# A change to a kernel

A Trainium2 kernel in raw Bass. Each change is traced through the code before it is run; then its result is given, and at the end why.

## The inputs

The reference program's inputs, by name, type and shape:

~~~text
dense_ctx: float32 [512, 16]
ids: int32 [512, 39]
tbl_0: float32 [1000, 16]
tbl_1: float32 [1000, 16]
tbl_2: float32 [1250, 16]
tbl_3: float32 [1000, 16]
tbl_4: float32 [1250, 16]
tbl_5: float32 [12500, 16]
tbl_6: float32 [12500, 16]
tbl_7: float32 [1250, 16]
tbl_8: float32 [125000, 16]
tbl_9: float32 [1000, 16]
tbl_10: float32 [125000, 16]
tbl_11: float32 [12500, 16]
tbl_12: float32 [12500, 16]
tbl_13: float32 [125000, 16]
tbl_14: float32 [1250, 16]
tbl_15: float32 [1000, 16]
tbl_16: float32 [125000, 16]
tbl_17: float32 [1250, 16]
tbl_18: float32 [12500, 16]
tbl_19: float32 [1250, 16]
tbl_20: float32 [125000, 16]
tbl_21: float32 [1000, 16]
tbl_22: float32 [12500, 16]
tbl_23: float32 [125000, 16]
tbl_24: float32 [1000, 16]
tbl_25: float32 [1000, 16]
tbl_26: float32 [12500, 16]
tbl_27: float32 [12500, 16]
tbl_28: float32 [1250, 16]
tbl_29: float32 [12500, 16]
tbl_30: float32 [12500, 16]
tbl_31: float32 [12500, 16]
tbl_32: float32 [125000, 16]
tbl_33: float32 [12500, 16]
tbl_34: float32 [1250, 16]
tbl_35: float32 [125000, 16]
tbl_36: float32 [1000, 16]
tbl_37: float32 [1250, 16]
tbl_38: float32 [12500, 16]
W_top1: float32 [400, 512]
b_top1: float32 [512]
W_top2: float32 [512, 256]
b_top2: float32 [256]
W_top3: float32 [256, 1]
L0_rec_f0: float32 [1521, 128]
L0_rec_f1: float32 [4992, 128]
L0_rec_f2: float32 [4992, 128]
~~~

## The kernel

This version passes the check below.

~~~python
import concourse.bass as bass
from concourse import mybir
from contextlib import ExitStack
B, F0, D, M = 512, 39, 16, 128
CH = 128
NCH = B // CH
TB = 128 // D
TPC = CH // TB
POS = CH * D
FP = F0 + 1
NS = (F0 + 1) // 2
SPT = 3
NK = -(-NS // SPT)
PAIR_ROWS = [F0 * len(range(k, NS, NK)) for k in range(NK)]
FACTOR_START = [-NK * j % F0 for j in range(SPT)]
PER = SPT * F0 + NK - 1
LATE = 7
NG = POS // 512
GT = TPC // NG
GB = CH // NG
GROUPS = [list(range(f, min(f + 4, F0))) for f in range(0, F0, 4)]
NQ = len(GROUPS)
RING = 5
ACT_Q = [0, 2, 3, 5, 6, 8]
DVE_Q = [q for q in range(NQ) if q not in ACT_Q]
NA = len(ACT_Q)
PRODS = 3
GRAM_AFTER = 8
STEPS = [("scale", [1, 0]), ("scale", [4]), ("add", [2, 3]), ("add", [5]), ("scale", [7]),
         ("add", [6]), ("scale", [9]), ("add", [8])]
NSTEPS = len(STEPS)
def step_of(q):
    return next(i for i, (_, used) in enumerate(STEPS) if q in used)
def step_before(i):
    earlier = [n for n in range(i) if STEPS[n][0] == STEPS[i][0]]
    return earlier[-1] + 1 if earlier else 0
EVENTS = [(0, "x0P", NG - 1), (0, "rows", 0), (0, "layer3", 0), (1, "x0T", 0), (1, "mlp1", 0), (2, "mlp2", 0),
          (3, "mlp3", 0), (5, "layer1", 0), (6, "x0P", 0), (9, "layer1", 1), (10, "x0P", 1), (13, "layer1", 2),
          (14, "x0P", 2), (15, "layer1", 3)]
VPAIRS, VPAIRS_AFTER, PPAIRS_AFTER = 3, {3: 0, 7: 1, 11: 2, 13: 3}, {3: 0, 7: 1, 11: 2, 14: 3}
PPAIRS = NK - VPAIRS
GATHERS = [0, 4, 4, 0, 1, 5, 4, 0, 1, 5, 4, 0, 1, 5, 0, 5]
assert sum(GATHERS) == F0
TAIL = ["layer3", "mlp1", "mlp2", "mlp3"]
X0T_USES = D // 4
PROLOGUE = [("x0T", 0)] + [("x0P", g) for g in range(NG - 1)] + [("layer1", g) for g in range(NG)]
def zero(c):
    return isinstance(c, int) and c == 0
PROLOGUE_LAYER1 = D // 4 + NG - 1
def uses_of(what):
    return {"x0T": X0T_USES, "rows": 0}.get(what, 1)
def events(first, last):
    out, n = [], 0
    for tile, what, g in EVENTS:
        if (first and what in TAIL) or (last and what not in TAIL and (what, g) != ("x0P", NG - 1)):
            continue
        out.append((tile, what, g, n))
        n += uses_of(what)
    return out, n
USES = events(False, False)[1]
USES0 = sum(uses_of(what) for what, _ in PROLOGUE)
BASE = USES0 + events(True, False)[1] - USES
assert USES % 2 == 0 and BASE > 0
def layer1_use(c, g):
    if zero(c):
        return (PROLOGUE_LAYER1 + g, 0)
    n = BASE - USES + next(n for _, what, group, n in events(False, False)[0] if (what, group) == ("layer1", g))
    assert n >= 0
    return (n, c)
def bank_of(use):
    return use[0] % 2
def filled(use):
    return use[1] * USES + (use[0] + 1)
def free_before(use):
    return use[1] * (USES // 2) + use[0] // 2
def taken_out(use):
    return use[1] * (USES // 2) + (use[0] // 2 + 1)
def build(nc, t):
    fp32, fp32r, i32, u32 = mybir.dt.float32, mybir.dt.float32r, mybir.dt.int32, mybir.dt.uint32
    ALU, ACT, AX = mybir.AluOpType, mybir.ActivationFunctionType, mybir.AxisListType
    ctx = ExitStack()
    with ctx:
        def sb(name, shape, dt=fp32):
            return ctx.enter_context(nc.sbuf_tensor(name, shape, dt))
        def sem(name):
            return ctx.enter_context(nc.semaphore(name))
        row_ids = sb("row_ids", [CH, 2, F0], i32)
        rows1 = sb("rows1", [CH, F0, D])
        rows = sb("rows", [CH, PER, D])
        x0per = sb("x0per", [PER, CH, D])
        factor = sb("factor", [SPT * F0, 2, 512])
        pairs = sb("pairs", [SPT * F0, 2, NK, 512])
        x0pos = sb("x0pos", [128, TPC, FP])
        x0diag = sb("x0diag", [128, 2, GT, TB, FP])
        x1h = sb("x1h", [M, POS], fp32r)
        x1l = sb("x1l", [M, POS], fp32r)
        w1 = sb("w1", [SPT * F0, NK, M])
        w2h = sb("w2h", [M, F0, M], fp32r)
        w2l = sb("w2l", [M, F0, M], fp32r)
        w3 = sb("w3", [M, F0, M])
        prod = sb("prod", [128, PRODS, 512])
        scaled = sb("scaled", [128, 2, 512])
        added = sb("added", [128, 2, 512])
        both = sb("both", [128, 512])
        x2 = sb("x2", [128, GT, M])
        gram = sb("gram", [M, FP, CH])
        w2raw = gram[:, 0:F0, :]
        periods = rows[:, 0:SPT * F0, :].rearrange("p (j f) d -> p j f d", f=F0)
        EARLY_F, LATE_F = slice(0, F0 - LATE), slice(F0 - LATE, F0)
        w1t = prod[0:SPT * F0, 0:2, :].rearrange("p a n -> p (a n)")[:, 0:NK * M].rearrange("p (k m) -> p k m", m=M)
        sum1 = sb("sum1", [M, NCH, CH])
        sum2 = sb("sum2", [M, CH])
        s3 = sb("s3", [M, CH])
        denseT = sb("denseT", [D, B])
        wt1 = sb("wt1", [128, 3, 512])
        wt1d = sb("wt1d", [D, 512])
        bt1 = sb("bt1", [128, 4])
        wt2 = sb("wt2", [128, 4, 256])
        bt2 = sb("bt2", [128, 2])
        wt3 = sb("wt3", [128, 2])
        h1 = sb("h1", [128, 4, CH])
        h2 = sb("h2", [128, 2, CH])
        y = sb("y", [1, B])
        ident = sb("ident", [128, 128])
        rowmask = sb("rowmask", [128, TB])
        ybank = [ctx.enter_context(nc.psum_tensor(f"ybank{i}", [128, 512], fp32)) for i in range(RING)]
        aux = [ctx.enter_context(nc.psum_tensor(f"aux{i}", [128, 512], fp32)) for i in range(2)]
        gbank = ctx.enter_context(nc.psum_tensor("gbank", [128, 512], fp32))
        w1_in, w2_in, w3_in, top_in = sem("w1_in"), sem("w2_in"), sem("w3_in"), sem("top_in")
        ids_in = sem("ids_in")
        next_ids_in = sem("next_ids_in")
        early_in, late_in = sem("early_in"), sem("late_in")
        rows_copied = sem("rows_copied")
        const_step = sem("const_step")
        w1_step = sem("w1_step")
        x0per_ready = sem("x0per_ready")
        factor_in = [sem("factor_in0"), sem("factor_in1")]
        shifted_in = [[sem(f"shifted_in{p}_{k}") for k in range(NK)] for p in range(2)]
        ppairs_ready = sem("ppairs_ready")
        vpairs_ready = sem("vpairs_ready")
        x0pos_ready = sem("x0pos_ready")
        diag_ready = sem("diag_ready")
        w2h_ready, w2l_ready = sem("w2h_ready"), sem("w2l_ready")
        x1h_ready = sem("x1h_ready")
        x1_ready = sem("x1_ready")
        y_ready = sem("y_ready")
        prod_ready = sem("prod_ready")
        acc_step = sem("acc_step")
        joined = sem("joined")
        folded = sem("folded")
        x2_ready = sem("x2_ready")
        gram_ready = sem("gram_ready")
        gram_drained = sem("gram_drained")
        aux_full = sem("aux_full")
        aux_drained = [sem("aux_drained0"), sem("aux_drained1")]
        out_done = sem("out_done")
        CONSTS = 6
        block = ctx.enter_context(nc.Block())
        def multiplied(c, g, k):
            if zero(c):
                return vpairs_ready, g * NK + k + 1
            if k < VPAIRS:
                return vpairs_ready, c * (NG * VPAIRS) + (NG * (NK - VPAIRS) + g * VPAIRS + k + 1)
            return ppairs_ready, c * (NG * PPAIRS) + ((g - NG) * PPAIRS + k - VPAIRS + 1)
        def slot_count(c, g, dmas):
            return c * (NG // 2 * 16 * dmas) + (g // 2 + 1) * 16 * dmas
        @block.sync
        def _(sp):
            sp.dma_start(row_ids[:, 0, :], t["ids"][0:CH, :]).then_inc(ids_in, 16)
            sp.dma_start(w1[:], t["w1a"]).then_inc(w1_in, 16)
            sp.dma_start(w1t[:, 1:NK, :], t["w1b"][:, 1:NK, :]).then_inc(w1_in, 16)
            sp.dma_start(w1t[F0:, 0, :], t["w1b"][F0:, 0, :]).then_inc(w1_in, 16)
            sp.dma_start(row_ids[:, 1, :], t["ids"][CH:2 * CH, :]).then_inc(next_ids_in, 16)
            def shift(c, g):
                if g == 0:
                    sp.wait_ge(x0per_ready, c + 1)
                if g >= 2:
                    sp.wait_ge(aux_full, filled(layer1_use(c, g - 2)))
                elif not zero(c):
                    sp.wait_ge(x1_ready, c * NG + (g - 1))
                for j, start in enumerate(FACTOR_START):
                    sp.dma_start(factor[j * F0:(j + 1) * F0, g % 2, :],
                                 x0per[start:start + F0, g * GB:(g + 1) * GB, :].rearrange("p b d -> p (b d)")
                                 ).then_inc(factor_in[g % 2], 16)
                for k in range(1, NK):
                    sp.dma_start(pairs[0:PAIR_ROWS[k], g % 2, k, :],
                                 x0per[k:k + PAIR_ROWS[k], g * GB:(g + 1) * GB, :].rearrange("p b d -> p (b d)")
                                 ).then_inc(shifted_in[g % 2][k], 16)
            def next_ids(c):
                sp.wait_ge(rows_copied, c)
                sp.dma_start(row_ids[:, 1, :], t["ids"][bass.ds(c * CH, CH), :]).then_inc(next_ids_in, 16)
            for g in range(NG):
                shift(0, g)
            with sp.Fori(1, NCH - 1) as c:
                for g in range(NG):
                    if g == 0:
                        next_ids(c + 1)
                    shift(c, g)
            for g in range(NG):
                shift(NCH - 1, g)
            last_use = (BASE + events(False, True)[1] + len(TAIL) - 1, NCH - 1)
            sp.wait_ge(aux_drained[bank_of(last_use)], taken_out(last_use))
            sp.dma_start(t["out"].rearrange("b o -> o b"), y[:]).then_inc(out_done, 16)
            sp.wait_ge(out_done, 16)
        @block.gpsimd
        def _(pool):
            def gather(slot, features):
                for f in features:
                    nc.gpsimd.indirect_dma_start(
                        rows1[:, f, :], None, t["tables"][f],
                        bass.IndirectOffsetOnAxis(ap=row_ids[:, slot, f:f + 1].bitcast(u32), axis=0)
                        ).then_inc(early_in if f < F0 - LATE else late_in, 16)
            def multiply_pairs(c, g):
                pool.wait_ge(factor_in[g % 2], slot_count(c, g, SPT))
                for k in range(VPAIRS, NK):
                    n = PAIR_ROWS[k]
                    pool.wait_ge(shifted_in[g % 2][k], slot_count(c, g, 1))
                    nc.gpsimd.tensor_tensor(pairs[0:n, g % 2, k, :], pairs[0:n, g % 2, k, :], factor[0:n, g % 2, :],
                                            ALU.mult).then_inc(ppairs_ready, 1)
            def spread_x0(c, g):
                if not zero(c) or g >= 2:
                    pool.wait_ge(gram_ready, c * TPC + ((g - 1) * GT + TPC))
                pool.wait_ge(x0pos_ready, c * NG + (g + 1))
                for i in range(GT):
                    last = nc.gpsimd.tensor_tensor(
                        x0diag[:, g % 2, i, :, :], x0pos[:, g * GT + i, :].unsqueeze(1).broadcast_to([128, TB, FP]),
                        rowmask[:].unsqueeze(2).broadcast_to([128, TB, FP]), ALU.mult)
                last.then_inc(diag_ready, 1)
            def fold(c, tt):
                slot = tt % 2
                done = c * TPC + tt
                pool.wait_ge(acc_step, c * (TPC * NSTEPS) + (tt + 2) * NSTEPS)
                nc.gpsimd.tensor_tensor(both[:], scaled[:, slot, :], added[:, slot, :], ALU.add).then_inc(joined, 1)
                pool.wait_ge(joined, done + 3)
                nc.gpsimd.tensor_tensor(both[:, 0:256], both[:, 0:256], both[:, 256:512], ALU.add).then_inc(folded, 1)
                pool.wait_ge(folded, done + 1)
                pool.wait_ge(gram_ready, done + (TPC - GT + 1))
                nc.gpsimd.tensor_tensor(x2[:, tt % GT, :], both[:, 0:128], both[:, 128:256],
                                        ALU.add).then_inc(x2_ready, 1)
            pool.sem_inc(joined, 2)
            pool.wait_ge(ids_in, 16)
            gather(0, range(F0))
            nc.gpsimd.memset(ident[:], 0.0).then_inc(const_step, 1)
            nc.gpsimd.memset(rowmask[:], 1.0).then_inc(const_step, 1)
            nc.gpsimd.memset(x0pos[:, :, F0:FP], 1.0).then_inc(const_step, 1)
            pool.wait_ge(const_step, 3)
            nc.gpsimd.affine_select(out=ident[:], in_=ident[:], compare_op=ALU.not_equal, fill=1.0, base=0,
                                    pattern=[[-1, 128]], channel_multiplier=1).then_inc(const_step, 1)
            nc.gpsimd.affine_select(out=rowmask[:], in_=rowmask[:], compare_op=ALU.is_ge, fill=0.0, base=0,
                                    pattern=[[-D, TB]], channel_multiplier=1).then_inc(const_step, 1)
            pool.wait_ge(const_step, 5)
            nc.gpsimd.affine_select(out=rowmask[:], in_=rowmask[:], compare_op=ALU.is_ge, fill=0.0, base=D - 1,
                                    pattern=[[D, TB]], channel_multiplier=-1).then_inc(const_step, 1)
            pool.wait_ge(const_step, CONSTS)
            pool.wait_ge(next_ids_in, 16)
            pool.wait_ge(rows_copied, 1)
            gather(1, range(F0))
            spread_x0(0, 0)
            def chunk(c, gathers, last):
                for tt in range(TPC):
                    g, i = tt // GT, tt % GT
                    if tt == 1 and gathers:
                        pool.wait_ge(next_ids_in, c * 16 + 32)
                        pool.wait_ge(rows_copied, c + 2)
                    fold(c, tt)
                    if i == 0 and g + 1 < NG:
                        spread_x0(c, g + 1)
                    elif i == 0 and not last:
                        spread_x0(c + 1, 0)
                    if tt in PPAIRS_AFTER and not last:
                        multiply_pairs(c + 1, PPAIRS_AFTER[tt])
                    if gathers:
                        gather(1, range(sum(GATHERS[:tt]), sum(GATHERS[:tt + 1])))
            with pool.Fori(0, NCH - 2) as c:
                chunk(c, True, False)
            chunk(NCH - 2, False, False)
            chunk(NCH - 1, False, True)
        @block.tensor
        def _(pe):
            def take_aux(use):
                if not (zero(use[1]) and use[0] < 2):
                    pe.wait_ge(aux_drained[bank_of(use)], free_before(use))
                return aux[bank_of(use)]
            def wait_use(use):
                pe.wait_ge(aux_drained[bank_of(use)], taken_out(use))
            def x0_transposed(c, g, use):
                pe.wait_ge(rows_copied, c + 1)
                for u in range(X0T_USES):
                    bank = take_aux((use[0] + u, use[1]))
                    for j in range(4):
                        last = nc.tensor.transpose(bank[0:PER, j * CH:(j + 1) * CH],
                                                   rows[:, :, 4 * u + j], ident[:])
                    last.then_inc(aux_full, 1)
            def wait_positions(c, use):
                pe.wait_ge(x0per_ready, c + 1)
                pe.wait_ge(aux_drained[bank_of(use)], free_before(use))
            def x0_positions(c, g, use):
                for i in range(GT):
                    tt = g * GT + i
                    last = nc.tensor.transpose(
                        aux[bank_of(use)][:, i * FP:i * FP + F0],
                        x0per[0:F0, tt * TB:(tt + 1) * TB, :].rearrange("p b d -> p (b d)"), ident[0:F0, 0:F0])
                last.then_inc(aux_full, 1)
            def layer1(c, g, use):
                bank = take_aux(use)
                for k, n in enumerate(PAIR_ROWS):
                    pe.wait_ge(*multiplied(c, g, k))
                    last = nc.tensor.matmul(bank[:], w1[0:n, k, :], pairs[0:n, g % 2, k, :],
                                            start=(k == 0), stop=(k == NK - 1))
                last.then_inc(aux_full, 1)
            def gram_product(c, tt):
                g, i = tt // GT, tt % GT
                if i == 0:
                    pe.wait_ge(diag_ready, c * NG + (g + 1))
                pe.wait_ge(x2_ready, c * TPC + (tt + 1))
                pe.wait_ge(gram_drained, c * TPC + (tt + 1))
                nc.tensor.matmul(gbank[:, 0:TB * FP], x2[:, i, :],
                                 x0diag[:, g % 2, i, :, :].rearrange("p r f -> p (r f)"),
                                 start=True, stop=True).then_inc(gram_ready, 1)
            def tile(c, tt):
                if tt % GT == 0:
                    pe.wait_ge(x1_ready, c * NG + (tt // GT + 1))
                for q, feats in enumerate(GROUPS):
                    before, back = (q - RING, 1) if q >= RING else (q - RING + NQ, 0)
                    if before in ACT_Q:
                        pe.wait_ge(prod_ready, c * (TPC * NA) + ((tt + back) * NA + ACT_Q.index(before) + 1))
                    else:
                        pe.wait_ge(acc_step, c * (TPC * NSTEPS) + ((tt + back) * NSTEPS + step_of(before) + 1))
                    n = len(feats) * M
                    out = ybank[q % RING][:, 0:n]
                    pos = slice(tt * 128, (tt + 1) * 128)
                    high = w2h[:, feats[0]:feats[-1] + 1, :].rearrange("p f m -> p (f m)")
                    low = w2l[:, feats[0]:feats[-1] + 1, :].rearrange("p f m -> p (f m)")
                    nc.tensor.matmul(out, x1h[:, pos], high, start=True, stop=False)
                    nc.tensor.matmul(out, x1h[:, pos], low, start=False, stop=False)
                    nc.tensor.matmul(out, x1l[:, pos], high, start=False, stop=True).then_inc(y_ready, 1)
                    if q == GRAM_AFTER and not (zero(c) and tt == 0):
                        gram_product(c, tt - 1)
            def layer3(c, g, use):
                pe.wait_ge(gram_drained, (c + 1) * TPC + 1)
                bank = take_aux(use)
                for f in range(F0):
                    last = nc.tensor.matmul(bank[:, 0:CH], w3[:, f, :], gram[:, f, :],
                                            start=(f == 0), stop=(f == F0 - 1))
                last.then_inc(aux_full, 1)
            def mlp1(c, g, use, before):
                wait_use(before)
                bank = take_aux(use)
                for i in range(4):
                    cols = slice(i * 128, (i + 1) * 128)
                    nc.tensor.matmul(bank[:, cols], wt1[:, 1, cols], sum2[:], start=True, stop=False)
                    nc.tensor.matmul(bank[:, cols], wt1[:, 0, cols],
                                     sum1[:, bass.ds(c, 1), :].rearrange("p c b -> p (c b)"), start=False, stop=False)
                    nc.tensor.matmul(bank[:, cols], wt1[:, 2, cols], s3[:], start=False, stop=False)
                    last = nc.tensor.matmul(bank[:, cols], wt1d[:, cols], denseT[:, bass.ds(c * CH, CH)],
                                            start=False, stop=True)
                last.then_inc(aux_full, 1)
            def mlp2(c, g, use, before):
                wait_use(before)
                bank = take_aux(use)
                for i in range(2):
                    for k in range(4):
                        last = nc.tensor.matmul(bank[:, i * CH:(i + 1) * CH], wt2[:, k, i * 128:(i + 1) * 128],
                                                h1[:, k, :], start=(k == 0), stop=(k == 3))
                last.then_inc(aux_full, 1)
            def mlp3(c, g, use, before):
                wait_use(before)
                bank = take_aux(use)
                for k in range(2):
                    last = nc.tensor.matmul(bank[0:1, 0:CH], wt3[:, k:k + 1], h2[:, k, :],
                                            start=(k == 0), stop=(k == 1))
                last.then_inc(aux_full, 1)
            prep = {"x0T": x0_transposed, "x0P": x0_positions, "layer1": layer1}
            mlp = {"mlp1": mlp1, "mlp2": mlp2, "mlp3": mlp3}
            def keep_busy(matmuls):
                for _ in range(matmuls):
                    nc.tensor.matmul(gbank[:], w1[:, 0, :], w1[:, 0:4, :].rearrange("p k m -> p (k m)"),
                                     start=True, stop=True)
            pe.sem_inc(gram_ready, TPC)
            pe.wait_ge(w1_step, 2)
            pe.wait_ge(early_in, 16 * (F0 - LATE))
            keep_busy(4)
            pe.wait_ge(const_step, CONSTS)
            use = (0, 0)
            for what, g in PROLOGUE:
                if what == "x0P":
                    wait_positions(0, use)
                if (what, g) == ("layer1", 0):
                    keep_busy(3)
                prep[what](0, g, use)
                use = (use[0] + uses_of(what), 0)
            pe.wait_ge(w2h_ready, 1)
            pe.wait_ge(w2l_ready, 1)
            pe.wait_ge(w3_in, 16)
            pe.wait_ge(top_in, 16 * 7)
            def chunk(c, first, last):
                todo, _ = events(first, last)
                base = (USES0, 0) if first else (BASE, c)
                tail_use = None
                for tt in range(TPC):
                    for after, what, g, n in todo:
                        if after == tt and what == "x0P":
                            back = g == NG - 1
                            if not back:
                                wait_positions(c + 1, (base[0] + n - 0, base[1]))
                    tile(c, tt)
                    for after, what, g, n in todo:
                        use = (base[0] + n, base[1])
                        if after != tt or what == "rows":
                            continue
                        if what == "layer3":
                            layer3(c - 1, g, use)
                            tail_use = use
                        elif what in mlp:
                            mlp[what](c - 1, g, use, tail_use)
                            tail_use = use
                        elif what == "x0P" and g == NG - 1:
                            x0_positions(c, g, use)
                        else:
                            prep[what](c + 1, g, use)
            def finish(c):
                use = (BASE + events(False, True)[1], c)
                pe.wait_ge(gram_drained, c * TPC + TPC)
                bank = take_aux(use)
                known = slice(0, CH - TB)
                for f in range(F0):
                    if f == 2 * F0 // 3:
                        gram_product(c, TPC - 1)
                    nc.tensor.matmul(bank[:, known], w3[:, f, :], gram[:, f, known], start=(f == 0), stop=(f == F0 - 1))
                pe.wait_ge(gram_drained, c * TPC + (TPC + 1))
                for f in range(F0):
                    last = nc.tensor.matmul(bank[:, CH - TB:CH], w3[:, f, :], gram[:, f, CH - TB:CH],
                                            start=(f == 0), stop=(f == F0 - 1))
                last.then_inc(aux_full, 1)
                for what in TAIL[1:]:
                    before, use = use, (use[0] + 1, c)
                    mlp[what](c, 0, use, before)
            chunk(0, True, False)
            with pe.Fori(1, NCH - 1) as c:
                chunk(c, False, False)
            chunk(NCH - 1, False, True)
            finish(NCH - 1)
        @block.scalar
        def _(act):
            act.dma_start(w2raw, t["f1"].rearrange("(f g) m -> g f m", g=M)).then_inc(w2_in, 16)
            act.dma_start(w3[:], t["f2"].rearrange("(f g) m -> g f m", g=M)).then_inc(w3_in, 16)
            act.dma_start(wt1[:], t["wt1"][0:384, :].rearrange("(k p) n -> p k n", p=128)).then_inc(top_in, 16)
            act.dma_start(wt1d[:], t["wt1"][384:400, :]).then_inc(top_in, 16)
            act.dma_start(wt2[:], t["wt2"].rearrange("(k p) n -> p k n", p=128)).then_inc(top_in, 16)
            act.dma_start(bt1[:], t["bt1"]).then_inc(top_in, 16)
            act.dma_start(bt2[:], t["bt2"]).then_inc(top_in, 16)
            act.dma_start(wt3[:], t["wt3"]).then_inc(top_in, 16)
            act.dma_start(denseT[:], t["denseT"]).then_inc(top_in, 16)
            act.sem_inc(prod_ready, NA)
            act.sem_inc(gram_drained, 1)
            act.wait_ge(w2_in, 16)
            nc.scalar.copy(w2h[:], w2raw).then_inc(w2h_ready, 1)
            def copy_rows(c, g, use):
                act.wait_ge(early_in, (c + 1) * (16 * (F0 - LATE)))
                for j in range(SPT):
                    nc.scalar.copy(periods[:, j, EARLY_F, :], rows1[:, EARLY_F, :])
                nc.scalar.copy(rows[:, SPT * F0:PER, :], rows1[:, 0:PER - SPT * F0, :])
                act.wait_ge(late_in, (c + 1) * (16 * LATE))
                nc.scalar.copy(periods[:, :, LATE_F, :], rows1[:, LATE_F, :].unsqueeze(1)
                               .broadcast_to([CH, SPT, LATE, D])).then_inc(rows_copied, 1)
            def x0_transposed(c, g, use):
                if isinstance(c, int) and c == 1:
                    act.wait_ge(*multiplied(0, NG - 1, NK - 1))
                elif not isinstance(c, int):
                    act.wait_ge(*multiplied(c - 1, NG - 1, VPAIRS - 1))
                    act.wait_ge(*multiplied(c - 1, NG - 1, NK - 1))
                for u in range(X0T_USES):
                    now = (use[0] + u, use[1])
                    act.wait_ge(aux_full, filled(now))
                    nc.scalar.copy(x0per[:, :, 4 * u:4 * (u + 1)].rearrange("p b d -> p d b"),
                                   aux[bank_of(now)][0:PER, :].rearrange("p (d b) -> p d b", d=4)
                                   ).then_inc(aux_drained[bank_of(now)], 1)
                for now in ((use[0] + X0T_USES - 2, use[1]), (use[0] + X0T_USES - 1, use[1])):
                    act.wait_ge(aux_drained[bank_of(now)], taken_out(now))
                act.sem_inc(x0per_ready, 1)
            def x0_positions(c, g, use):
                if not zero(c):
                    act.wait_ge(x2_ready, c * TPC + ((g + 1) * GT - TPC))
                    act.wait_ge(diag_ready, c * NG + (g + 1 - NG))
                act.wait_ge(aux_full, filled(use))
                nc.scalar.copy(x0pos[:, g * GT:(g + 1) * GT, 0:F0],
                               aux[bank_of(use)][:, 0:GT * FP].rearrange("p (t f) -> p t f", f=FP)[:, :, 0:F0]
                               ).then_inc(aux_drained[bank_of(use)], 1)
                act.wait_ge(aux_drained[bank_of(use)], taken_out(use))
                act.sem_inc(x0pos_ready, 1)
            def layer1(c, g, use):
                act.wait_ge(aux_full, filled(use))
                nc.scalar.copy(x1h[:, 512 * g:512 * (g + 1)], aux[bank_of(use)][:]).then_inc(x1h_ready, 1)
            def gram_out(c, tt):
                act.wait_ge(gram_ready, c * TPC + tt + (TPC + 1))
                col = (TPC - 1) * TB if isinstance(tt, int) and tt < 0 else tt * TB
                nc.scalar.copy(gram[:, :, bass.ds(col, TB)].rearrange("p f r -> p r f"),
                               gbank[:, 0:TB * FP].rearrange("p (r f) -> p r f", f=FP)).then_inc(gram_drained, 1)
            def tile(c, tt, with_gram):
                for i, q in enumerate(ACT_Q):
                    ahead = NSTEPS if i >= PRODS else 0
                    act.wait_ge(acc_step, c * (TPC * NSTEPS) + tt * NSTEPS + (ahead + step_of(ACT_Q[(i - PRODS) % NA]) + 1))
                    act.wait_ge(y_ready, c * (TPC * NQ) + tt * NQ + (q + 1))
                    for j, f in enumerate(GROUPS[q]):
                        last = nc.scalar.activation(prod[:, i % PRODS, j * M:(j + 1) * M],
                                                    ybank[q % RING][:, j * M:(j + 1) * M], ACT.Copy,
                                                    scale=x0pos[:, bass.ds(tt, 1), f:f + 1].rearrange("p t f -> p (t f)"))
                    last.then_inc(prod_ready, 1)
                    if q == GRAM_AFTER and with_gram:
                        gram_out(c, tt - 1)
            def layer3(c, g, use):
                act.wait_ge(aux_full, filled(use))
                nc.scalar.copy(sum2[:], gram[:, F0, :])
                nc.scalar.copy(s3[:], aux[bank_of(use)][:, 0:CH]).then_inc(aux_drained[bank_of(use)], 1)
            def mlp1(c, g, use):
                act.wait_ge(aux_full, filled(use))
                for i in range(4):
                    last = nc.scalar.activation(h1[:, i, :], aux[bank_of(use)][:, i * CH:(i + 1) * CH], ACT.Relu,
                                                bias=bt1[:, i:i + 1])
                last.then_inc(aux_drained[bank_of(use)], 1)
            def mlp2(c, g, use):
                act.wait_ge(aux_full, filled(use))
                for i in range(2):
                    last = nc.scalar.activation(h2[:, i, :], aux[bank_of(use)][:, i * CH:(i + 1) * CH], ACT.Relu,
                                                bias=bt2[:, i:i + 1])
                last.then_inc(aux_drained[bank_of(use)], 1)
            def mlp3(c, g, use):
                act.wait_ge(aux_full, filled(use))
                nc.scalar.copy(y[:, bass.ds(c * CH, CH)],
                               aux[bank_of(use)][0:1, 0:CH]).then_inc(aux_drained[bank_of(use)], 1)
            prep = {"rows": copy_rows, "x0T": x0_transposed, "x0P": x0_positions, "layer1": layer1}
            tail = {"layer3": layer3, "mlp1": mlp1, "mlp2": mlp2, "mlp3": mlp3}
            copy_rows(0, 0, None)
            use = (0, 0)
            for what, g in PROLOGUE:
                prep[what](0, g, use)
                use = (use[0] + uses_of(what), 0)
            act.wait_ge(top_in, 16 * 7)
            def chunk(c, first, last):
                todo, _ = events(first, last)
                base = (USES0, 0) if first else (BASE, c)
                tt = 0
                while tt < TPC:
                    if tt % GT == 0:
                        act.wait_ge(x0pos_ready, c * NG + (tt // GT + 1))
                    stop = min([after for after, *_ in todo if after >= tt] + [(tt // GT + 1) * GT - 1]) + 1
                    if stop - tt == 1 or tt == 0:
                        tile(c, tt, not (first and tt == 0))
                        stop = tt + 1
                    else:
                        with act.Fori(tt, stop) as i:
                            tile(c, i, True)
                    for after, what, g, n in todo:
                        use = (base[0] + n, base[1])
                        if after != stop - 1:
                            continue
                        if what in tail:
                            tail[what](c - 1, g, use)
                        else:
                            prep[what](c if (what, g) == ("x0P", NG - 1) else c + 1, g, use)
                    tt = stop
            def finish(c):
                gram_out(c, TPC - 1)
                use = (BASE + events(False, True)[1], c)
                for what in TAIL:
                    tail[what](c, 0, use)
                    use = (use[0] + 1, c)
            chunk(0, True, False)
            with act.Fori(1, NCH - 1) as c:
                chunk(c, False, False)
            chunk(NCH - 1, False, True)
            finish(NCH - 1)
        @block.vector
        def _(dve):
            dve.sem_inc(acc_step, NSTEPS)
            nc.vector.memset(w1t[0:F0, 0, :], 0.0).then_inc(w1_step, 1)
            dve.wait_ge(w1_step, 1)
            dve.wait_ge(w1_in, 16 * 3)
            nc.vector.tensor_tensor(w1[:], w1[:], w1t[:], ALU.add).then_inc(w1_step, 1)
            dve.wait_ge(w2h_ready, 1)
            nc.vector.tensor_tensor(w2l[:], w2raw, w2h[:].bitcast(fp32), ALU.subtract).then_inc(w2l_ready, 1)
            def multiply_pairs(c, g, tiles):
                for k in range(tiles):
                    n = PAIR_ROWS[k]
                    if k == 0:
                        dve.wait_ge(factor_in[g % 2], slot_count(c, g, SPT))
                        shifted = x0per[0:n, g * GB:(g + 1) * GB, :].rearrange("p b d -> p (b d)")
                    else:
                        dve.wait_ge(shifted_in[g % 2][k], slot_count(c, g, 1))
                        shifted = pairs[0:n, g % 2, k, :]
                    nc.vector.tensor_tensor(pairs[0:n, g % 2, k, :], shifted, factor[0:n, g % 2, :],
                                            ALU.mult).then_inc(vpairs_ready, 1)
            def layer1(c, g, use):
                cols = slice(512 * g, 512 * (g + 1))
                dve.wait_ge(x1h_ready, c * NG + (g + 1))
                bank = aux[bank_of(use)]
                nc.vector.tensor_tensor(x1l[:, cols], bank[:], x1h[:, cols].bitcast(fp32),
                                        ALU.subtract).then_inc(x1_ready, 1)
                nc.vector.tensor_reduce(sum1[:, bass.ds(c, 1), g * GB:(g + 1) * GB].rearrange("p c b -> p (c b)"),
                                        bank[:].rearrange("p (b d) -> p b d", d=D), AX.X,
                                        ALU.add).then_inc(aux_drained[bank_of(use)], 1)
            multiply_pairs(0, 0, NK)
            for g in range(NG):
                if g + 1 < NG:
                    multiply_pairs(0, g + 1, NK)
                layer1(0, g, layer1_use(0, g))
            def tiles(c, g, start, stop):
                with dve.Fori(start // 2, stop // 2) as pair:
                    for slot in range(2):
                        tile(c, g, pair * 2 + slot, slot)
            def tile(c, g, tt, slot):
                done = c * (TPC * NSTEPS) + (tt + 1) * NSTEPS
                groups = c * (TPC * NQ) + tt * NQ
                products = c * (TPC * NA) + (tt + 1) * NA
                dve.wait_ge(x0pos_ready, c * NG + (g + 1))
                def product(q):
                    i = ACT_Q.index(q)
                    dve.wait_ge(prod_ready, products + (i + 1))
                    return prod[:, i % PRODS, :]
                dve.wait_ge(joined, c * TPC + tt + 1)
                for i, (kind, used) in enumerate(STEPS):
                    if step_before(i):
                        dve.wait_ge(acc_step, done + step_before(i))
                    if kind == "scale":
                        q = used[0]
                        start = product(used[1]) if len(used) > 1 else scaled[:, slot, :]
                        dve.wait_ge(y_ready, groups + (q + 1))
                        for j, f in enumerate(GROUPS[q]):
                            cols = slice(j * M, (j + 1) * M)
                            last = nc.vector.scalar_tensor_tensor(
                                out=scaled[:, slot, cols], in0=ybank[q % RING][:, cols],
                                scalar=x0pos[:, bass.ds(tt, 1), f:f + 1].rearrange("p t f -> p (t f)"),
                                in1=start[:, cols], op0=ALU.mult, op1=ALU.add)
                    else:
                        terms = [product(q) for q in used]
                        last = nc.vector.tensor_tensor(
                            added[:, slot, :], terms[0], terms[1] if len(terms) > 1 else added[:, slot, :], ALU.add)
                    last.then_inc(acc_step, 1)
            def chunk(c, first, last):
                after = {tile + 1: g for tile, what, g, _ in events(first, last)[0] if what == "layer1"}
                start = 0
                for stop in range(2, TPC + 1, 2):
                    if stop % GT == 0 or stop in after or stop - 1 in VPAIRS_AFTER:
                        tiles(c, start // GT, start, stop)
                        start = stop
                    if stop - 1 in VPAIRS_AFTER and not last:
                        multiply_pairs(c + 1, VPAIRS_AFTER[stop - 1], VPAIRS)
                    if stop in after:
                        layer1(c + 1, after[stop], layer1_use(c + 1, after[stop]))
            chunk(0, True, False)
            with dve.Fori(1, NCH - 1) as c:
                chunk(c, False, False)
            chunk(NCH - 1, False, True)
def pair_rows():
    pairs = [[((i - NK * j) % F0, (i + k) % F0) for k in range(NK)] for j in range(SPT) for i in range(F0)]
    return [[f * F0 + g for f, g in p] for p in pairs], [[g * F0 + f for f, g in p] for p in pairs]
def kernel(**inputs):
    import numpy as np
    import concourse.bacc as bacc
    from concourse.bass_utils import run_bass_kernel_spmd
    nc = bacc.Bacc("TRN2", target_bir_lowering=False, num_devices=1)
    arrays = {}
    def dram(name, a):
        a = np.ascontiguousarray(a)
        name = f"in_{name}"
        arrays[name] = a
        return nc.dram_tensor(name, a.shape, mybir.dt.from_np(a.dtype), kind="ExternalInput").ap()
    first, second = pair_rows()
    f0 = np.asarray(inputs["L0_rec_f0"])
    t = {
        "ids": dram("ids", inputs["ids"]),
        "tables": [dram(f"table{f}", inputs[f"tbl_{f}"]) for f in range(F0)],
        "w1a": dram("w1a", f0[first]),
        "w1b": dram("w1b", f0[second]),
        "f1": dram("f1", inputs["L0_rec_f1"]),
        "f2": dram("f2", inputs["L0_rec_f2"]),
        "denseT": dram("denseT", np.asarray(inputs["dense_ctx"]).T),
        "wt1": dram("wt1", inputs["W_top1"]),
        "wt2": dram("wt2", inputs["W_top2"]),
        "bt1": dram("bt1", np.asarray(inputs["b_top1"]).reshape(4, 128).T),
        "bt2": dram("bt2", np.asarray(inputs["b_top2"]).reshape(2, 128).T),
        "wt3": dram("wt3", np.asarray(inputs["W_top3"]).reshape(2, 128).T),
        "out": nc.dram_tensor("out", (B, 1), mybir.dt.float32, kind="ExternalOutput").ap(),
    }
    build(nc, t)
    r = run_bass_kernel_spmd(nc, [arrays], core_ids=[0])
    return r.results[0]["out"]
~~~

## The check

Each version is built for the chip and then run in the instruction-level simulator with its race detector on. The run must end, and the outputs must be finite and agree with the reference within bounds. A version can fail by a data race, a semaphore race, a deadlock, NaN or inf, wrong values, a read of memory that it has not written, or a refusal by the build. The simulator fills memory that was never written with NaN and refuses most reads of bytes that still belong to an earlier tile.

## Change 1, to the kernel above

~~~diff
--- before.py
+++ after.py
@@ -34,12 +34,13 @@
 def step_before(i):
     earlier = [n for n in range(i) if STEPS[n][0] == STEPS[i][0]]
     return earlier[-1] + 1 if earlier else 0
-EVENTS = [(0, "x0P", NG - 1), (0, "rows", 0), (0, "layer3", 0), (1, "x0T", 0), (1, "mlp1", 0), (2, "mlp2", 0),
+EVENTS = [(0, "x0P", NG - 1), (0, "x0T", 0), (0, "layer3", 0), (1, "mlp1", 0), (2, "mlp2", 0),
           (3, "mlp3", 0), (5, "layer1", 0), (6, "x0P", 0), (9, "layer1", 1), (10, "x0P", 1), (13, "layer1", 2),
-          (14, "x0P", 2), (15, "layer1", 3)]
-VPAIRS, VPAIRS_AFTER, PPAIRS_AFTER = 3, {3: 0, 7: 1, 11: 2, 13: 3}, {3: 0, 7: 1, 11: 2, 14: 3}
+          (14, "x0P", 2), (15, "layer1", 3),
+          (15, "rows", 0)]
+VPAIRS, VPAIRS_AFTER, PPAIRS_AFTER = 3, {1: 0, 5: 1, 9: 2, 13: 3}, {3: 0, 7: 1, 11: 2, 14: 3}
 PPAIRS = NK - VPAIRS
-GATHERS = [0, 4, 4, 0, 1, 5, 4, 0, 1, 5, 4, 0, 1, 5, 0, 5]
+GATHERS = [4, 4, 4, 1, 2, 5, 4, 1, 2, 5, 4, 1, 2, 0, 0, 0]
 assert sum(GATHERS) == F0
 TAIL = ["layer3", "mlp1", "mlp2", "mlp3"]
 X0T_USES = D // 4
@@ -259,7 +260,7 @@
             def chunk(c, gathers, last):
                 for tt in range(TPC):
                     g, i = tt // GT, tt % GT
-                    if tt == 1 and gathers:
+                    if tt == 0 and gathers:
                         pool.wait_ge(next_ids_in, c * 16 + 32)
                         pool.wait_ge(rows_copied, c + 2)
                     fold(c, tt)
@@ -419,19 +420,10 @@
                         else:
                             prep[what](c + 1, g, use)
             def finish(c):
+                keep_busy(4)
+                gram_product(c, TPC - 1)
                 use = (BASE + events(False, True)[1], c)
-                pe.wait_ge(gram_drained, c * TPC + TPC)
-                bank = take_aux(use)
-                known = slice(0, CH - TB)
-                for f in range(F0):
-                    if f == 2 * F0 // 3:
-                        gram_product(c, TPC - 1)
-                    nc.tensor.matmul(bank[:, known], w3[:, f, :], gram[:, f, known], start=(f == 0), stop=(f == F0 - 1))
-                pe.wait_ge(gram_drained, c * TPC + (TPC + 1))
-                for f in range(F0):
-                    last = nc.tensor.matmul(bank[:, CH - TB:CH], w3[:, f, :], gram[:, f, CH - TB:CH],
-                                            start=(f == 0), stop=(f == F0 - 1))
-                last.then_inc(aux_full, 1)
+                layer3(c, 0, use)
                 for what in TAIL[1:]:
                     before, use = use, (use[0] + 1, c)
                     mlp[what](c, 0, use, before)
@@ -455,7 +447,7 @@
             act.sem_inc(gram_drained, 1)
             act.wait_ge(w2_in, 16)
             nc.scalar.copy(w2h[:], w2raw).then_inc(w2h_ready, 1)
-            def copy_rows(c, g, use):
+            def copy_rows(c):
                 act.wait_ge(early_in, (c + 1) * (16 * (F0 - LATE)))
                 for j in range(SPT):
                     nc.scalar.copy(periods[:, j, EARLY_F, :], rows1[:, EARLY_F, :])
@@ -509,8 +501,9 @@
                     if q == GRAM_AFTER and with_gram:
                         gram_out(c, tt - 1)
             def layer3(c, g, use):
+                act.wait_ge(gram_drained, (c + 1) * TPC + 1)
+                nc.scalar.copy(sum2[:], gram[:, F0, :])
                 act.wait_ge(aux_full, filled(use))
-                nc.scalar.copy(sum2[:], gram[:, F0, :])
                 nc.scalar.copy(s3[:], aux[bank_of(use)][:, 0:CH]).then_inc(aux_drained[bank_of(use)], 1)
             def mlp1(c, g, use):
                 act.wait_ge(aux_full, filled(use))
@@ -528,15 +521,16 @@
                 act.wait_ge(aux_full, filled(use))
                 nc.scalar.copy(y[:, bass.ds(c * CH, CH)],
                                aux[bank_of(use)][0:1, 0:CH]).then_inc(aux_drained[bank_of(use)], 1)
-            prep = {"rows": copy_rows, "x0T": x0_transposed, "x0P": x0_positions, "layer1": layer1}
+            prep = {"x0T": x0_transposed, "x0P": x0_positions, "layer1": layer1}
             tail = {"layer3": layer3, "mlp1": mlp1, "mlp2": mlp2, "mlp3": mlp3}
-            copy_rows(0, 0, None)
+            copy_rows(0)
             use = (0, 0)
             for what, g in PROLOGUE:
                 prep[what](0, g, use)
                 use = (use[0] + uses_of(what), 0)
+            copy_rows(1)
             act.wait_ge(top_in, 16 * 7)
-            def chunk(c, first, last):
+            def chunk(c, first, last, copies):
                 todo, _ = events(first, last)
                 base = (USES0, 0) if first else (BASE, c)
                 tt = 0
@@ -554,7 +548,10 @@
                         use = (base[0] + n, base[1])
                         if after != stop - 1:
                             continue
-                        if what in tail:
+                        if what == "rows":
+                            if copies:
+                                copy_rows(c + 2)
+                        elif what in tail:
                             tail[what](c - 1, g, use)
                         else:
                             prep[what](c if (what, g) == ("x0P", NG - 1) else c + 1, g, use)
@@ -565,10 +562,11 @@
                 for what in TAIL:
                     tail[what](c, 0, use)
                     use = (use[0] + 1, c)
-            chunk(0, True, False)
-            with act.Fori(1, NCH - 1) as c:
-                chunk(c, False, False)
-            chunk(NCH - 1, False, True)
+            chunk(0, True, False, True)
+            with act.Fori(1, NCH - 2) as c:
+                chunk(c, False, False, True)
+            chunk(NCH - 2, False, False, False)
+            chunk(NCH - 1, False, True, False)
             finish(NCH - 1)
         @block.vector
         def _(dve):
~~~

### Trace

1. The diff, in order.
 - `EVENTS`: x0T moves to tile 0 ahead of layer3, and rows moves to tile 15. `VPAIRS_AFTER` becomes {1,5,9,13}. `GATHERS` is redistributed.
 - Pool `chunk`: the waits on `next_ids_in` and `rows_copied` move from tt 1 to tt 0.
 - PE `finish`: the split layer3 is removed. `keep_busy(4)` on `gbank`, `gram_product`, and a plain `layer3` replace it.
 - ACT `copy_rows(c)`: new signature, called for 0, for 1 after the prologue, and for `c + 2` at tile 15 (buffers `rows`, `rows1`, semaphore `rows_copied`).
 - ACT `layer3`: waits on `gram_drained` and copies `sum2` before the `aux_full` wait.
 - ACT loops: chunk NCH-2 is peeled off without copies.

2. Event numbering. NG=4, TPC=16, NCH=4, NK=7. The order is x0P 0, x0T 1-4, layer3 5, mlp1-3 6-8, layer1_0 9, x0P 10, layer1_1 11, x0P 12, layer1_2 13, x0P 14, layer1_3 15, so USES=16. USES0=4+3+4=11. The first chunk adds 12, so BASE=11+12-16=7. `layer1_use(1,0)` is (7-16+9, 1)=(0,1), filled at 17. In chunk 0 layer1_0 has n=5, use 16, filled 17. These agree, and both asserts hold.

3. Could the x0P back use, which takes no bank wait itself, now overwrite a live bank? In chunk 0 it is use 11, bank 1; the previous bank-1 use is 9 (layer1 g=2), drained by DVE before its tile 0. PE's tile 0 waits on DVE's tile-0 `acc_step` for q=6 (before=1), so that drain is over. In later chunks the previous user is x0P 2, copied by ACT before its tile-0 products, on which PE waits at q=5. x0T and layer3 use `take_aux`.

4. `rows` and `rows_copied`. `copy_rows(0)` makes 1. `copy_rows(1)` needs early_in 2·512, supplied by the Pool prologue's `gather(1, range(F0))` after rows_copied 1. It overwrites `rows`, which PE read in x0T(0); ACT already waited `aux_full` for all four uses there. Count: 2. Chunk 0's x0T(1) waits `c + 1` with c=1, i.e. 2. At tile 15 of chunk 0 `copy_rows(2)` makes 3, which chunk 1's x0T(2) needs; chunk 1 makes 4 for chunk 2. The `Fori(1, NCH - 2)` makes one trip, so the copies stop at chunk index 3. The counts close.

5. Could Pool or SP hang on the earlier wait? Pool chunk 0, tt 0 waits next_ids_in 32 and rows_copied 2. SP's `next_ids(2)` waits rows_copied 2 and sits before `shift(1, 0)`, so only the prologue's shifts precede it. Pool chunk 1 waits 48 and 3. SP reaches `next_ids(3)` after `shift(1, 3)`, which needs `aux_full` of layer1(1,1) from chunk 0, tile 9. ACT reaches `copy_rows(2)` after layer1(1,3), whose Pool products come at tt 14 of chunk 0. Neither depends on Pool chunk 1. Overwriting slot 1 of `row_ids` is safe because rows_copied implies the gathers landed.

6. `GATHERS`: 4+4+4+1+2+5+4+1+2+5+4+1+2 = 39, so the assert holds. `rows1` is rewritten only after rows_copied ≥ c+2, the copy of its previous contents.

7. `VPAIRS_AFTER`. DVE after tile 1 waits `factor_in[0]` from `shift(c+1,0)`, which needs x0per_ready c+2, posted by ACT after tile 0. ACT's wait for the old pairs concerns chunk c's products, made during chunk c-1. After tile 5, g=1 needs x1_ready 4(c+1), i.e. layer1(c,3). After tile 9, g=2 needs layer1(c+1,0), issued by PE after tile 5 with Pool's g=0 products from tt 3. After tile 13, g=3 needs layer1(c+1,1) from tile 9. No cycle appears. The DVE stops (2,4,6,8,10,12,14,16) stay even.

8. ACT `layer3`. In chunk c it is called with c-1 and waits 16c+1; `gram_drained` starts at 1 and `gram_out(c, -1)` ran in tile 0, so it is met. In `finish` it waits 65 = 1+64, met by `gram_out(3, 15)`. `sum2` was last read by mlp1 of the chunk before, whose `aux_full` ACT awaited. The PE reads of `gram` end before ACT moves on to tile 1, by the `aux_full` wait.

9. `finish` on PE. The removed lines carried `pe.wait_ge(gram_drained, c * TPC + TPC)`, which is 64, i.e. `gram_out(3, 14)` done. The new first line is `keep_busy(4)`, which writes `gbank[:]` over 512 columns and holds no wait. Does something else order it behind `gram_out(3, 14)`, which reads `gbank[:, 0:TB * FP]`?

10. Last trip on PE: tile(3,15), q=8 issues `gram_product(3, 14)` into `gbank`. Then q=9 has before=4, a DVE group, and waits acc_step 3·128+16·8+2. That is DVE's second step of tile 15, which needs, of ACT's products of tile 15, only the q=0 one, and y_ready of q=4. After q=9 the last chunk has no event at tile 15, so `keep_busy` comes next.

11. On ACT, `gram_out(3, 14)` follows the q=8 product of tile 15 and needs gram_ready for product 14. PE waits for neither the q=8 product nor `gram_drained` before `keep_busy`. The wait on `gram_drained` inside `gram_product(c, 15)` comes after the four matmuls. The prologue's uses of `keep_busy` are harmless since `gbank` holds nothing yet; this one is not.

12. The clash is a PE write and an ACT read of one PSUM bank on the same quadrants. The Trainium skill's page on PSUM says such accesses collide with no arbitration, and must be guarded by a semaphore. Only the short q=9 matmuls separate product 14 from the overwrite, while ACT's 320-element copy starts after that product. Overlap is therefore likely, and the order is absent on every schedule. A late read would also put `w1` products into `gram`.

13. Weighing: numbering, row copies, gathers, shifts and pair products close with exact counts, and no hang was found before the end. The fault left is the unguarded `keep_busy(4)` on `gbank` in `finish`. The race detector should report it before wrong outputs are compared. The forecast is a data race on `gbank` between PE and ACT.

Verdict before the run: it fails with a data race (chance of passing: 4 in 100).

### Result

The version failed with a data race.

~~~text
PsumBankConflict: PSUM bank conflict (core 0): Activation READ(gbank) and the earlier PE WRITE(gbank) both use PSUM bank 7, partitions 0-31, and nothing orders them: the earlier instruction is PE instruction #2429 and engine Activation is only synchronized with PE instructions through #2422.
Prior Instruction I-4211 :  PE Matmult out=[dt.float32@gbank_set:[[512, 128], [1, 512]]] in=[dt.float32@w1_set:[[896, 117], [1, 512]], dt.float32@w1_set:[[896, 117], [1, 128]]] start_tensor_calc=True stop_tensor_calc=True tile_size=(128, 128) tile_position=(0, 0) 
Current Instruction I-8652 : ACT TensorCopy out=[dt.float32@gram_set:R[Activation_tmp_8659][[5120, 128], [1, 8], [128, 40]]] in=[dt.float32@gbank_set:[[512, 128], [1, 320]]]  update:S[gram_drained]++1
~~~

## Trying a fix

Step 9 found it. Prior I-4211 is a `keep_busy` matmul of `finish` writing `gbank`; current I-8652 is `gram_out` reading it. PE #2429 lies beyond #2422, the last PE instruction Activation is synchronized with. A repair must restore the wait for 64 before `keep_busy(4)`.

~~~diff
--- before.py
+++ after.py
@@ -421,4 +421,5 @@
                             prep[what](c + 1, g, use)
             def finish(c):
+                pe.wait_ge(gram_drained, c * TPC + TPC)
                 keep_busy(4)
                 gram_product(c, TPC - 1)
~~~

`gram_drained` starts at 1 and `gram_out(3, 14)` is the 63rd drain, so 64 proves that read over. ACT needs only product 14 for it, issued before the wait, so no cycle arises. The peeled chunk gives `x0_transposed` an integer 3 and loses its explicit pair waits, but `aux_full` of `layer1(2, 3)` at tile 15 already implies those products. A pass is likely; the risk is another hidden ordering. Chance of passing: 91 in 100.

The patched version passed the check.

The run confirms that the race on `gbank` is gone and that no second fault shows in the simulator; the patched version was not run on a chip. The patch cures the fault and gives up only the overlap of the fill with copy 14. The forecast's "ACT needs only product 14" is false: the q=8 product also waits for `acc_step` and `y_ready`, though neither waits for the new line. That a repair "must" restore the wait before `keep_busy(4)` is also too strong: leaving out the fill would remove the fault too, because `gram_product(c, TPC - 1)` waits for 64 itself.

## Why change 1 failed

The deciding rule, from the Trainium skill's PSUM page, is that two engines using one bank and quadrant must be ordered by a semaphore. Before the change, `pe.wait_ge(gram_drained, c * TPC + TPC)` opened `finish`, and no fill stood there. A chip can be harmed: by that page an overlap raises `PSUM_COLLISION` and mostly corrupts the read, while by the code a later read would take `w1` products into `gram`.

The trace in hindsight. The forecast was right, and for the right cause. Steps 9 to 11 decided it, and they hold: the removed wait of 64, the q=9 wait that bypasses ACT's copy, and the remaining `gram_drained` wait placed after the fill. Recounted, USES is 16, USES0 11, BASE 7, the `GATHERS` sum 39 and the `acc_step` target 514. The patched version keeps the moved row copies, earlier gathers, DVE pair schedule and early `sum2` copy, so its pass agrees with steps 3 to 8, in the simulator only. Step 12's "likely" overlap on a chip was not run.

To carry over. When filler matmuls are added or a block with its waits is removed, check that the other engines' last accesses to the bank being overwritten are ordered before the next write into it, directly or through other waits. A filler write counts as much as the next real product.
